# A change to a kernel

A Trainium2 kernel in raw Bass. Each change is traced through the code before it is run; then its result is given, and at the end why.

## The inputs

From the reference program:

~~~python
kernel_name = 'mk_decoder_postln_d4_seqx_r8_c3b6ec'
~~~

The reference program's inputs, by name, type and shape:

~~~text
x: float32 [8, 128, 256]
ctx_1024: float32 [8, 128, 128]
fside_BxSx2_0: float32 [8, 128, 2]
mask_BxS2_bf1: bool [8, 128]
L0_attn_Win: float32 [12320, 256]
L0_attn_Wout: float32 [256, 2048]
L0_attn_A_log: float32 [32]
L0_attn_dt_bias: float32 [32]
L0_attn_conv_w_x: float32 [32, 64, 4]
L0_attn_conv_w_b: float32 [32, 128, 4]
L0_attn_conv_w_c: float32 [32, 128, 4]
L0_xattn_Wq: float32 [256, 256]
L0_xattn_Wkv: float32 [128, 512]
L0_xattn_Wout: float32 [256, 256]
L0_xattn_bout: float32 [256]
L0_ffn_Wr: float32 [256, 8]
L0_ffn_br: float32 [8]
L0_ffn_Wd: float32 [8, 256, 16]
L0_ffn_bd: float32 [8, 16]
L0_ffn_Wu: float32 [8, 16, 256]
L0_ffn_bu: float32 [8, 256]
L1_attn_W_x: float32 [96, 256]
L1_attn_W_dt: float32 [256, 64]
L1_attn_b_dt: float32 [256]
L1_attn_A_log: float32 [256, 16]
L1_attn_D: float32 [256]
L1_xattn_Wq: float32 [256, 256]
L1_xattn_bq: float32 [256]
L1_xattn_Wk: float32 [128, 256]
L1_xattn_bk: float32 [256]
L1_xattn_Wv: float32 [128, 256]
L1_xattn_bv: float32 [256]
L1_xattn_Wkv_dca: float32 [128, 512]
L1_xattn_bkv_dca: float32 [512]
L1_xattn_qn_w: float32 [16]
L1_xattn_qn_b: float32 [16]
L1_xattn_kn_w: float32 [16]
L1_xattn_kn_b: float32 [16]
L1_xattn_kn_dca_w: float32 [16]
L1_xattn_kn_dca_b: float32 [16]
L1_xattn_Wo: float32 [256, 256]
L1_xattn_bo: float32 [256]
L1_ffn_w1: float32 [704, 256]
L1_ffn_w2: float32 [256, 704]
L1_ffn_w3: float32 [704, 256]
L2_attn_Wq: float32 [256, 256]
L2_attn_bq: float32 [256]
L2_attn_Wk: float32 [256, 256]
L2_attn_bk: float32 [256]
L2_attn_Wv: float32 [256, 256]
L2_attn_bv: float32 [256]
L2_attn_Wo: float32 [256, 256]
L2_attn_bo: float32 [256]
L2_xattn_Wq: float32 [256, 2048]
L2_xattn_Wk: float32 [128, 1024]
L2_xattn_Wv: float32 [128, 1024]
L2_xattn_Wo: float32 [2048, 256]
L2_ffn_weight: float32 [256, 256]
L2_ffn_scale: float32 [256]
L2_ffn_expert_masks: float32 [32, 256, 256]
L2_ffn_router_w: float32 [32, 256]
L3_attn_Wq: float32 [256, 256]
L3_attn_Wk: float32 [256, 256]
L3_attn_Wv: float32 [256, 256]
L3_attn_Wo: float32 [256, 256]
L3_xattn_Wq: float32 [256, 256]
L3_xattn_Wkv: float32 [128, 512]
L3_xattn_Wout: float32 [256, 256]
L3_xattn_bout: float32 [256]
L3_ffn_w_gate: float32 [704, 256]
L3_ffn_w_up: float32 [704, 256]
L3_ffn_w_down: float32 [256, 704]
L3_ffn_up_reorder_index: int32 [256]
L3_ffn_down_reorder_index: int32 [704]
~~~

## The kernel

This version passes the check below. Parts that the changes do not touch are left out, as marked.

~~~python
from collections import namedtuple
from contextlib import ExitStack
import numpy as np
import concourse.bass as bass
from concourse import mybir
F32 = mybir.dt.float32
F32R = mybir.dt.float32r
BF16 = mybir.dt.bfloat16
F16 = mybir.dt.float16
I32 = mybir.dt.int32
U16 = mybir.dt.uint16
ALU = mybir.AluOpType
ACT = mybir.ActivationFunctionType
AX = mybir.AxisListType
P = 128
B = 8
D = 256
DC = D // P
T = B * P
SSM_H = 32
# ... lines 21 to 28 left out
        self.sem = ctx.enter_context(nc.semaphore(name))
        self.base = 0
        self.here = 0
    def up(self, trips=1):
        self.here += trips
        return self.sem
    def at(self, n):
        return n + (self.base + CREDIT + 1)
# ... lines 37 to 39 left out
class Chain:
    def __init__(self, nc, ctx, name):
        self.sem = ctx.enter_context(nc.semaphore(name))
        self.n = 0
        self.loop = None
    def then(self, eng, ins):
        self.n += 1
        ins.then_inc(self.sem, 1)
        eng.wait_ge(self.sem, self.n if self.loop is None else self.loop + self.n)
    def enter(self, i, per_trip):
        self.before, self.per_trip = self.n, per_trip
        self.loop = i * per_trip
    def leave(self, trips):
        assert self.n - self.before == self.per_trip, (self.n - self.before, self.per_trip)
        self.n = self.before + trips * self.per_trip
        self.loop = None
def rows(a):
    k = a.shape[0] // P
    return a.reshape(k, P, -1).transpose(1, 0, 2).reshape(P, -1)
def tall(a):
    out = np.zeros((-(-a.shape[0] // P) * P, a.shape[1]), a.dtype)
    out[:a.shape[0]] = a
    return out
def padded(a):
# ... lines 64 to 69 stand in the diff
def column(v):
    return np.asarray(v).reshape(-1, P).T
def swap_pairs(w):
    n = w.shape[1]
    return w.reshape(w.shape[0], n // 2, 2)[:, :, ::-1].reshape(w.shape[0], n)
def pack_rope_attention(i, pre):
    wq, wkv = i[pre + "Wq"], i[pre + "Wkv"]
    wk, wv = wkv[:, :D], wkv[:, D:]
    return [("wq", rows(wq)), ("wq_swapped", rows(swap_pairs(wq))), ("wk", wk), ("wk_swapped", swap_pairs(wk)),
            ("wv", wv), ("wo", rows(i[pre + "Wout"])), ("bo", everywhere(i[pre + "bout"]))]
def pack_self_attention(i, pre, bias):
    out = [("wq", rows(i[pre + "Wq"].T)), ("wk", rows(i[pre + "Wk"].T)), ("wv", rows(i[pre + "Wv"].T)),
           ("wo", rows(i[pre + "Wo"].T))]
    if bias:
        out += [("bq", column(i[pre + "bq"])), ("bk", column(i[pre + "bk"])), ("bv", everywhere(i[pre + "bv"])),
                ("bo", everywhere(i[pre + "bo"]))]
# ... lines 86 to 88 left out
def pack(i, name):
    pre = name + "_"
    if name in ("L0_xattn", "L3_xattn"):
        return pack_rope_attention(i, pre)
    if name in ("L2_attn", "L3_attn"):
        return pack_self_attention(i, pre, name == "L2_attn")
    if name == "L0_attn":
        return [("wo", rows(i[pre + "Wout"].T)), ("w_dt", rows(i[pre + "Win"][-SSM_H:].T)), ("a_log", everywhere(i[pre + "A_log"])),
                ("dt_bias", everywhere(i[pre + "dt_bias"])),
                ("conv", np.stack([ssm_tiles(i[pre + "conv_w_x"], i[pre + "conv_w_b"], i[pre + "conv_w_c"])[h] for h in range(SSM_H // 2)], 1)
                 .reshape(P, -1))]
    if name == "L1_xattn":
        H, hd = 16, 16
        heads = lambda a: a.reshape(-1, H, 2 * hd)
        keys = lambda a: heads(a)[:, :, :hd].reshape(-1, D)
        values = lambda a: heads(a)[:, :, hd:].reshape(-1, D)
        w = np.concatenate([i[pre + "Wk"], i[pre + "Wv"]], axis=1)
        b = np.concatenate([i[pre + "bk"], i[pre + "bv"]])[None]
        w_dca, b_dca = i[pre + "Wkv_dca"], i[pre + "bkv_dca"][None]
        n = P - DCA
        none = np.zeros((1, D), b.dtype)
        by_token = lambda first, rest: np.concatenate([np.repeat(first, n, axis=0), np.repeat(rest, DCA, axis=0)])
        norm = [(k, np.tile(i[pre + k], P // hd)[:, None]) for k in ("qn_w", "qn_b", "kn_w", "kn_b", "kn_dca_w", "kn_dca_b")]
        return [("wq", rows(i[pre + "Wq"])), ("bq", everywhere(i[pre + "bq"])), ("wk", keys(w)), ("wv", values(w)),
                ("wk_dca", w_dca[:, :D]), ("wv_dca", w_dca[:, D:]), ("bk", by_token(keys(b), b_dca[:, :D])),
                ("bv", np.concatenate([by_token(values(b), none), by_token(none, b_dca[:, D:])], axis=1)),
                ("wo", rows(i[pre + "Wo"])), ("bo", everywhere(i[pre + "bo"])), *norm]
    if name == "L2_xattn":
        by_head = lambda a: a.reshape(a.shape[0], -1, P).transpose(2, 1, 0).reshape(P, -1)
        return [("wq", by_head(i[pre + "Wq"])), ("wk", by_head(i[pre + "Wk"])), ("wv", by_head(i[pre + "Wv"])), ("wo", rows(i[pre + "Wo"]))]
    if name == "L0_ffn":
# ... lines 120 to 126 stand in the diff
        return [("wx_dt", rows(wx[:, :RANK])), ("wx_bc", rows(np.concatenate([bc, bc, bc], axis=1))), ("w_dt", i[pre + "W_dt"].T),
                ("b_dt", column(i[pre + "b_dt"])), ("a_log", rows(i[pre + "A_log"])), ("d", column(i[pre + "D"]))]
    if name == "L1_ffn":
        return [("up", np.concatenate([rows(i[pre + "w1"].T), rows(i[pre + "w3"].T)], axis=1)),
                ("down", rows(tall(i[pre + "w2"].T)))]
    if name == "L2_ffn":
        return [("router", rows(i[pre + "router_w"].T)), ("weight", rows(i[pre + "weight"].T)), ("scale", everywhere(i[pre + "scale"]))]
    if name == "L3_ffn":
        return [("gate", rows(tall(i[pre + "w_gate"]))), ("up", rows(tall(i[pre + "w_up"]))), ("down", rows(i[pre + "w_down"])),
                ("count", everywhere(np.arange(HID, dtype=np.float32)))]
    return []
def ssm_tiles(x, b, c):
    n = SSM_H // 2
    x = x.reshape(n, 1, P, -1)
    b, c = b.reshape(n, 2, P, -1), c.reshape(n, 2, P, -1)
    return np.concatenate([x, b, c], axis=1).transpose(0, 2, 1, 3)
def ssm_weights(w):
    n = SSM_H // 2
    wx, wz, wb, wc, _ = np.split(w, np.cumsum([SSM_H * 64, SSM_H * 64, SSM_H * P, SSM_H * P]))
    tiles = ssm_tiles(wx, wb, wc).transpose(0, 3, 2, 1).reshape(n, D, 5 * P)
    z = wz.reshape(n, P, D).transpose(0, 2, 1)
    tiles = np.concatenate([tiles, np.zeros_like(z)], axis=2).reshape(n, DC, P, 2, 3 * P).transpose(0, 3, 2, 1, 4)
    return tiles, wz.T.reshape(DC, P, 4, 4 * P).transpose(2, 1, 0, 3)
# ... lines 150 to 181 left out
    at, out = 0, {}
# ... lines 183 to 204 left out
class Program:
    def __init__(self, nc, dram, layouts, out, ctx):
        self.nc, self.dram, self.layouts, self.out = nc, dram, layouts, out
        sb = lambda name, shape, dt=F32: ctx.enter_context(nc.sbuf_tensor(name, shape, dt))
        self.psum = ctx.enter_context(nc.psum_tensor("psum", [P, 8 * 512], F32))
        self.bank = [self.psum[:, n * 512:(n + 1) * 512] for n in range(8)]
# ... lines 211 to 225 left out
    def c(self, name):
        at, n = self.layouts["const"][0][name]
        return self.const[:, at:at + n]
    def c16(self, name):
        at, n = CONST16[name]
        return self.const16[:, at:at + n]
    def w(self, name):
        at, n = self.layouts[SUBLAYERS[self.sub]][0][name]
        return self.arena[self.sub % 2][:, at:at + n]
    def wc(self, name, chunks):
        return self.w(name).rearrange("p (k n) -> p k n", k=chunks)
# ... lines 237 to 248 left out
    def _(sync):
        for sig in p.signals.values():
            sync.sem_inc(sig.sem, CREDIT)
def load_inputs(p, x, const):
    nc, s = p.nc, p.s
    with nc.Block(no_gpsimd_drain=True) as block:
        @block.sync
        def _(sync):
            for dst, src in ((p.X[:, :, :], x), (p.const[:, :], const)):
                sync.dma_start(dst, src).then_inc(s.loaded.up(16), 16)
            n = p.layouts[SUBLAYERS[p.sub]][1]
            if n:
                sync.dma_start(p.arena[p.sub % 2][:, :n], p.dram[SUBLAYERS[p.sub]]).then_inc(s.loaded.up(16), 16)
            sync.wait_ge(s.loaded.sem, s.loaded.at(s.loaded.here - 1))
# ... lines 263 to 267 left out
            nc.vector.tensor_copy(p.c16("ident"), p.c("ident"))
# ... lines 269 to 279 left out
        def _(pe):
            for b in range(B):
                for c in range(DC):
                    ins = nc.tensor.transpose(p.bank[b // 2][:, (b % 2 * DC + c) * P:(b % 2 * DC + c + 1) * P],
                                              p.X[:, b, c * P:(c + 1) * P], p.c("ident"))
                if b % 2:
                    ins.then_inc(s.xT_psum.up(), 1)
        @block.scalar
        def _(act):
            for j in range(B // 2):
                act.wait_ge(s.xT_psum.sem, s.xT_psum.at(j))
                xT_out(nc.scalar.copy, p, j, p.bank[j])
    p.close()
def xT_out(copy, p, j, bank):
    dst = p.XT[:, :, 2 * j * P:(2 * j + 2) * P].rearrange("p c (b t) -> p b c t", b=2)
    return copy(dst, bank[:, :].rearrange("p (b c t) -> p b c t", b=2, c=DC))
def epilogue(p, O=None, y=None, bias=None, last=False):
    nc, s, bank = p.nc, p.s, p.bank
    with ExitStack() as ctx, nc.Block(no_gpsimd_drain=True) as block:
        sb = lambda name, shape, dt=F32: ctx.enter_context(nc.sbuf_tensor(f"{name}_{p.sub}", shape, dt))
        OT = sb("OT", [P, B, DC, P]) if O is not None else None
# ... lines 301 to 304 left out
        added = sb("added", [P, B, D]) if y is not None or O is not None else None
        J = B // 2
        @block.sync
        def _(sync):
            if p.weights_total is not None:
                sync.wait_ge(s.weights_loaded.sem, p.weights_total)
            if last:
                for j in range(J):
                    sync.wait_ge(s.x_ready.sem, s.x_ready.at(j))
                    sync.dma_start(p.out[:, 2 * j:2 * j + 2, :], p.X[:, 2 * j:2 * j + 2, :]).then_inc(s.stored.up(16), 16)
                sync.wait_ge(s.stored.sem, s.stored.at(s.stored.here - 1))
        @block.tensor
        def _(pe):
            for j in range(J + 1):
                if O is not None and j < J:
                    for b in (2 * j, 2 * j + 1):
                        for c in range(DC):
                            k = b % 2 * DC + c
                            ins = nc.tensor.transpose(bank[4 + j][:, k * P:(k + 1) * P], O[:, b, c * P:(c + 1) * P],
                                                      p.c("ident"))
                    ins.then_inc(s.oT_psum.up(), 1)
# ... lines 326 to 339 stand in the diff
                    pe.wait_ge(s.x_ready.sem, s.x_ready.at(j))
                    for b in (2 * j, 2 * j + 1):
                        for c in range(DC):
                            k = b % 2 * DC + c
                            ins = nc.tensor.transpose(bank[4 + j][:, k * P:(k + 1) * P], p.X[:, b, c * P:(c + 1) * P],
                                                      p.c("ident"))
                    ins.then_inc(s.xT_psum.up(), 1)
        @block.scalar
        def _(act):
            if O is not None:
                for j in range(J):
                    act.wait_ge(s.oT_psum.sem, s.oT_psum.at(j))
                    nc.scalar.copy(OT[:, 2 * j:2 * j + 2, :, :].rearrange("p b c t -> p (b c t)"), bank[4 + j][:, :]
                                   ).then_inc(s.oT_ready.up(), 1)
            for j in range(J + 2):
# ... lines 355 to 358 left out
                if j >= 2 and not last:
                    act.wait_ge(s.xT_psum.sem, s.xT_psum.at(j - 2))
                    xT_out(nc.scalar.copy, p, j - 2, bank[4 + j - 2])
# ... lines 362 to 388 left out
        def _(pool):
            if bias is not None:
                both = bias.rearrange("p (o n) -> p o n", o=1).broadcast_to([P, 2, D])
                for j in range(J):
                    nc.gpsimd.tensor_tensor(p.X[:, 2 * j:2 * j + 2, :], p.X[:, 2 * j:2 * j + 2, :], both, ALU.add
                                            ).then_inc(s.bias_added.up(), 1)
# ... lines 395 to 400 left out
        for kind, _, eng in kinds:
# ... lines 402 to 413 left out
def project(p, QT, KT, V, rope, cross, scale, biased, heads):
    nc, s, bank = p.nc, p.s, p.bank
# ... lines 416 to 423 left out
    tiles = Tiles(p, kinds)
    with ExitStack() as ctx, nc.Block(no_gpsimd_drain=True) as block:
# ... lines 426 to 431 left out
        def _(pool):
            nc.gpsimd.memset(by_head[:, :, :, 0, hd], 1.0)
            nc.gpsimd.memset(V[:, :, heads * (hd + 1):], 0.0)
        @block.sync
        def _(sync):
            p.load_next(sync)
# ... lines 438 to 455 left out
        def _(act):
            for n, name, k in tiles.of("act"):
                act.wait_ge(s.tile_ready.sem, s.tile_ready.at(n))
                if name == "wv":
                    ins = nc.scalar.copy(values(k), of_head(bank[n % 8][:, :]))
                else:
                    dst = (QT if name == "wq" else KT)[:, k[0], k[1] * 512:(k[1] + 1) * 512]
                    ins = nc.scalar.mul(dst, bank[n % 8][:, :], scale if name == "wq" else 1.0)
                ins.then_inc(s.tile_out_act.up(), 1)
        @block.vector
        def _(dve):
            for n, name, k in tiles.of("dve"):
# ... lines 468 to 476 left out
                dst = (QT if name[:2] == "wq" else KT)[:, k[0], half]
# ... lines 478 to 490 left out
def attend(p, QT, KT, V, O, heads, causal=False, parts=((0, P),), beside=None):
    nc, s, bank = p.nc, p.s, p.bank
# ... lines 493 to 502 left out
    with ExitStack() as ctx, nc.Block(no_gpsimd_drain=True) as block:
        sb = lambda name, shape, dt=F32: ctx.enter_context(nc.sbuf_tensor(f"{name}_{p.sub}", shape, dt))
# ... lines 505 to 515 left out
        half = sb("half", [P, 2, D]) if np_ == 2 else None
# ... lines 517 to 521 left out
        group = lambda r: slice(32 * r, 32 * r + 32)
        @block.sync
        def _(sync):
            sync.dma_start(pick_bits[:, :], p.dram["pick"][:, (np_ - 1) * 4 * P:np_ * 4 * P]).then_inc(s.loaded.up(16), 16)
        @block.gpsimd
        def _(pool):
            nc.gpsimd.memset(pieces[:, :, :], 0.0).then_inc(s.values_spread.up(), 1)
            for b in range(B):
# ... lines 530 to 533 left out
                for c in range(DC):
                    ins = nc.gpsimd.tensor_tensor(K1[:, b % 2, c, :, :], KT[:, c:c + 1, t].broadcast_to([P, per_row, P]),
                                                  within.rearrange("p (h o) -> p h o", o=1).broadcast_to([P, per_row, P]), ALU.mult)
                    ins.then_inc(s.operands_ready.up(), 1)
# ... lines 538 to 542 left out
        def _(pe):
            def score(u, r):
                b, c0 = u // per_b, (u % per_b) * span
                if r == 0:
                    pe.wait_ge(s.operands_ready.sem, s.operands_ready.at(b * DC + c0 + span - 1))
# ... lines 548 to 560 left out
                    ins = nc.tensor.matmul(score_bank(r)[:, :], p.c16("ident"), p.c16("after_row"), start=False, stop=True)
                ins.then_inc(s.scores_ready.up(), 1)
            def turn_limits(u):
                pe.wait_ge(s.limits_ready.sem, s.limits_ready.at(u))
                nc.tensor.transpose(turned, pieces[:, u % 2, :], p.c16("ident")).then_inc(s.limitsT_psum.up(), 1)
# ... lines 566 to 577 left out
                        nc.tensor.matmul(exponents[r][:, :], p.c16("ident"), p.c16("before_row"), start=False, stop=False)
# ... lines 579 to 607 left out
                        ins = nc.tensor.transpose(turned_bank(k)[:, slot * P:(slot + 1) * P], heads_read[:, u % 2, k, slot, :], p.c("ident"))
# ... lines 609 to 635 left out
        def _(act):
            nc.scalar.preload_act_table(ACT.Exp)
            def copy_read(u):
                for k in range(np_):
# ... lines 640 to 642 left out
                    nc.scalar.copy(heads_read[:, u % 2, k, :, :].rearrange("p h q -> p (h q)"), raw_bank(k)[:, :]).then_inc(s.read_copied.up(), 1)
            for u in range(U + 2):
                if u < U:
                    act.wait_ge(s.limitsT_psum.sem, s.limitsT_psum.at(u))
                    nc.scalar.copy(piecesT[:, u % 2, :], turned).then_inc(s.limitsT_ready.up(), 1)
                if u >= 2 and np_ == 1:
                    copy_read(u - 2)
                if u < U:
# ... lines 651 to 653 left out
                    for k in range(2):
                        nc.scalar.activation(PT[:, u % 2, 2 * k:2 * k + 2, :, :].rearrange("p r h q -> p (r h q)"),
                                             p.psum[:, (2 + 2 * k) * 512:(4 + 2 * k) * 512], ACT.Exp).then_inc(s.probs_ready.up(), 1)
# ... lines 657 to 705 left out
    nc, s, bank = p.nc, p.s, p.bank
    with ExitStack() as ctx, nc.Block(no_gpsimd_drain=True) as block:
        sb = lambda name, shape, dt=F32: ctx.enter_context(nc.sbuf_tensor(name, shape, dt))
# ... lines 709 to 712 left out
        def _(sync):
            sync.dma_start(position[:, :], pos).then_inc(s.loaded.up(16), 16)
            sync.dma_start(p.ctxT[:, :], ctxT).then_inc(s.weights_loaded.up(16), 16)
            sync.wait_ge(s.weights_loaded.sem, s.weights_loaded.at(15))
        @block.tensor
        def _(pe):
            pe.wait_ge(s.loaded.sem, s.loaded.at(15))
            for half in range(2):
                ins = nc.tensor.matmul(bank[half][:, :], p.c("angle")[0:2, :], position[:, half * 512:(half + 1) * 512],
                                       start=True, stop=True)
            ins.then_inc(s.tile_ready.up(), 1)
# ... lines 724 to 737 left out
        def _(act):
            act.wait_ge(s.x_ready.sem, s.x_ready.at(0))
            nc.scalar.activation(p.sin[:, :], angle[:, :], ACT.Sin)
            nc.scalar.activation(p.cos[:, :], turns[:, :], ACT.Sin, bias=p.tiny[:, 2:3], scale=-1.0)
    p.close()
def attention_sublayer(p, heads, rope=False, cross=False, biased=False, causal=False):
    nc = p.nc
    with ExitStack() as ctx:
        sb = lambda name, shape, dt=F32: ctx.enter_context(nc.sbuf_tensor(f"{name}_{p.sub}", shape, dt))
        QT, KT, V = sb("QT", [P, DC, T]), sb("KT", [P, DC, T]), sb("V", [P, B, D + heads + 32])
        O = sb("O", [P, B, D])
# ... lines 749 to 751 left out
def two_part_attention(p):
    nc, s, bank = p.nc, p.s, p.bank
    H, hd = 16, 16
    n_main = P - DCA
    with ExitStack() as ctx:
        sb = lambda name, shape, dt=F32: ctx.enter_context(nc.sbuf_tensor(f"{name}_{p.sub}", shape, dt))
        QT, KT, V = sb("QT", [P, DC, T]), sb("KT", [P, DC, T]), sb("V", [P, B, 2 * (D + H) + 32])
        O = sb("O", [P, B, D])
        ternary = p.ternary
        with ExitStack() as inner:
# ... lines 762 to 771 left out
            with nc.Block(no_gpsimd_drain=True) as block:
                @block.sync
                def _(sync):
                    p.load_next(sync)
                @block.gpsimd
                def _(pool):
# ... lines 778 to 784 left out
                    nc.gpsimd.tensor_copy(token(ctx_dca)[:, :, n_main:], token(p.ctxT)[:, :, n_main:]
                                          ).then_inc(s.operands_ready.up(), 1)
                @block.tensor
                def _(pe):
                    wq = p.wc("wq", DC)
                    for n, (kind, k) in enumerate(tiles):
                        if n >= 8:
                            pe.wait_ge(s.tile_out_dve.sem, s.tile_out_dve.at(n - 8))
                        if kind == "k" and k == 0:
                            pe.wait_ge(s.operands_ready.sem, s.operands_ready.at(0))
                        for b in ((k,) if kind == "v" else (2 * k, 2 * k + 1)):
                            t = slice(b * P, (b + 1) * P)
                            dst = bank[n % 8][:, b % 2 * D:(b % 2 + 1) * D]
# ... lines 798 to 824 left out
            with nc.Block(no_gpsimd_drain=True) as block:
                @block.vector
                def _(dve):
# ... lines 828 to 849 left out
                    for j in range(B // 2):
                        dve.wait_ge(s.xT_psum.sem, s.xT_psum.at(B // 2 + j))
                        dst, src = transposed(1, j)
# ... lines 853 to 857 left out
                def _(act):
# ... lines 859 to 868 left out
                    for j in range(B // 2):
                        act.wait_ge(s.xT_psum.sem, s.xT_psum.at(j))
                        dst, src = transposed(0, j)
# ... lines 872 to 883 left out
                                ins = nc.tensor.transpose(bank[n][:, at * P:(at + 1) * P], raw[k][:, b, c * P:(c + 1) * P], p.c("ident"))
# ... lines 885 to 888 left out
def grouped_attention(p):
    nc, s, bank = p.nc, p.s, p.bank
    H, KV = 16, 8
    G = H // 4
    N = B * G
    with ExitStack() as ctx:
        sb = lambda name, shape, dt=F32: ctx.enter_context(nc.sbuf_tensor(name, shape, dt))
# ... lines 896 to 905 left out
        sums = sb("sums_g", [P, 2, 4])
# ... lines 907 to 909 left out
        OT = sb("OT_g", [P, 2, 4, P])
# ... lines 911 to 916 left out
        wo = p.wc("wo", H)
# ... lines 918 to 922 left out
        with nc.Block(no_gpsimd_drain=True) as block:
            @block.sync
            def _(sync):
                sync.dma_start(mask_u8[:, :], p.dram["mask_columns"]).then_inc(s.loaded.up(16), 16)
                sync.dma_start(row_u8[:, :], p.dram["mask_row"]).then_inc(s.loaded.up(16), 16)
                sync.dma_start(values[:, :, :], p.dram["ctx_rows"]).then_inc(s.loaded.up(16), 16)
            @block.gpsimd
            def _(pool):
                pool.wait_ge(s.loaded.sem, s.loaded.at(47))
                p.pool_chain.then(pool, nc.gpsimd.tensor_copy(mask[:, :], mask_u8[:, :]))
                nc.gpsimd.tensor_scalar(neg_row[:, :], row_u8[:, :], 1.0, -NEG, ALU.subtract, ALU.mult).then_inc(s.masked_ready.up(), 1)
                nc.gpsimd.tensor_tensor(values[:, :, :], values[:, :, :], mask[:, :].rearrange("p (b o) -> p b o", o=1).broadcast_to([P, B, P]), ALU.mult
                                        ).then_inc(s.operands_ready.up(), 1)
            @block.tensor
            def _(pe):
# ... lines 938 to 944 left out
                pe.wait_ge(s.operands_ready.sem, s.operands_ready.at(0))
# ... lines 946 to 954 left out
            def _(act):
                nc.scalar.copy(XT_hi[:, :, :], p.XT[:, :, :]).then_inc(s.x_ready.up(), 1)
                for j in range(H // 2):
                    act.wait_ge(s.tile_ready.sem, s.tile_ready.at(j))
                    nc.scalar.activation(M[:, 0, 2 * j:2 * j + 2, :, :].rearrange("p h c n -> p (h c n)"), bank[j][:, :], ACT.Copy, scale=scale
                                         ).then_inc(s.tile_out_act.up(), 1)
                for j in range(0, H // 2, 2):
                    act.wait_ge(s.tile_ready.sem, s.tile_ready.at(H // 2 + j))
                    nc.scalar.copy(onward[:, 2 * j:2 * j + 2, :].rearrange("p h n -> p (h n)"), bank[j][:, :])
# ... lines 964 to 976 left out
        with nc.Block(no_gpsimd_drain=True) as block:
            @block.sync
            def _(sync):
                p.load_next(sync)
                for n, (at, cols, _, _, _) in enumerate(fp8.jobs):
                    if n >= 2:
                        sync.wait_ge(s.wq_ready.sem, s.wq_ready.at(n - 2))
                    sync.dma_start(stage[:, n % 2, :cols], p.dram["L3_ffn"][:, at:at + cols]).then_inc(staged[n % 2].up(16), 16)
# ... lines 985 to 1014 left out
                        ins = nc.tensor.transpose(psumT[n % 2][:, h * P:(h + 1) * P], probs[:, n % 2, h, :], p.c("ident"))
# ... lines 1016 to 1044 left out
            def _(act):
                nc.scalar.preload_act_table(ACT.Exp)
                for n in range(N + 3):
# ... lines 1048 to 1055 left out
                    if n >= 3:
# ... lines 1057 to 1059 left out
                        nc.scalar.copy(OT[:, (n - 3) % 2, :, :].rearrange("p h t -> p (h t)"), psumO[(n - 3) % 2][:, :]).then_inc(s.oT_ready.up(), 1)
# ... lines 1061 to 1111 left out
        sb = lambda name, shape, dt=F32: ctx.enter_context(p.nc.sbuf_tensor(name, shape, dt))
        where = p.layouts["L3_ffn"][0]
        self.jobs, self.at, total = [], [], 0
# ... lines 1115 to 1128 left out
    then = lambda ins: p.dve_chain.then(dve, ins)
# ... lines 1130 to 1135 left out
def quantise_x(p, dve, fp8, xq, xtop, xby, xback, v, big, inv):
    nc = p.nc
    then = lambda ins: p.dve_chain.then(dve, ins)
# ... lines 1139 to 1146 left out
    for lo in (0, 4):
# ... lines 1148 to 1151 left out
        dst = xq[:, rows_, :].rearrange("p b n -> p (b n)")
# ... lines 1153 to 1159 left out
        sb = lambda name, shape, dt=F32: ctx.enter_context(p.nc.sbuf_tensor(name, shape, dt))
# ... lines 1161 to 1163 left out
        self.sums, self.scale, self.inv = sb("abs_sums", [P, 3]), sb("weight_scale", [P, 3]), sb("weight_inv", [P, 3])
        sub = SUBLAYERS.index("L1_ffn")
        of = lambda name: p.arena[sub % 2][:, p.layouts["L1_ffn"][0][name][0]:sum(p.layouts["L1_ffn"][0][name])]
# ... lines 1167 to 1173 left out
        then = lambda ins: self.p.dve_chain.then(dve, ins)
# ... lines 1175 to 1180 left out
def fp8_weights(p, up16, down16, spread, then_x):
    nc, s, bank = p.nc, p.s, p.bank
    jobs, top = p.fp8.jobs, p.fp8.top
    with ExitStack() as ctx, nc.Block(no_gpsimd_drain=True) as block:
        sb = lambda name, shape, dt=F32: ctx.enter_context(nc.sbuf_tensor(name, shape, dt))
# ... lines 1186 to 1192 left out
        def _(sync):
            sync.dma_start(index[:, :], p.dram["down_index"]).then_inc(s.loaded.up(16), 16)
        @block.vector
        def _(dve):
            then = lambda ins: p.dve_chain.then(dve, ins)
            for n, (_, _, K, _, _) in enumerate(jobs):
                nc.vector.tensor_scalar(diag[:K, n, :], p.c("ident")[:K, :], top[:K, n:n + 1], None, ALU.mult).then_inc(s.wq_ready.up(), 1)
            dve.wait_ge(s.loaded.sem, s.loaded.at(15))
            then(nc.vector.tensor_copy(indexf[:, :], index[:, :]))
            for c in range(HC):
                ins = nc.vector.tensor_scalar(perm[:KH[c], c, :], p.w("count")[:KH[c], :], indexf[:KH[c], c:c + 1], None, ALU.is_equal)
            ins.then_inc(s.operands_ready.up(), 1)
            then_x(dve)
        @block.tensor
        def _(pe):
# ... lines 1208 to 1213 left out
                    ins = nc.tensor.transpose(wide(n % 2)[:m, k * P:k * P + K], p.fp8.of(n)[:, k * P:k * P + m], p.c16("ident")[:K, :K])
                ins.then_inc(s.wT_psum.up(), 1)
            pe.wait_ge(s.wT_ready.sem, s.wT_ready.at(len(jobs) - 1))
            pe.wait_ge(s.operands_ready.sem, s.operands_ready.at(0))
# ... lines 1218 to 1240 left out
    nc, s, bank = p.nc, p.s, p.bank
    with ExitStack() as ctx:
        sb = lambda name, shape, dt=F32: ctx.enter_context(nc.sbuf_tensor(f"{name}_{p.sub}", shape, dt))
# ... lines 1244 to 1253 left out
        up = sb("up", [P, 2, HID])
# ... lines 1255 to 1270 left out
                def _(sync):
                    p.load_next(sync)
                @block.vector
                def _(dve):
                    then_x(dve)
# ... lines 1276 to 1304 left out
                            ins = nc.tensor.transpose(wide(6 + r)[:KH[c], c * P:(c + 1) * P], hq[:, r, c * P:c * P + KH[c]], p.c16("ident"))
# ... lines 1306 to 1389 left out
def state_space(p):
    nc, s, bank = p.nc, p.s, p.bank
    PAIRS, TILES, TAPS = SSM_H // 2, 5, 4
    weights_here = (s.weights0, s.weights1)
    with ExitStack() as ctx:
        sb = lambda name, shape, dt=F32: ctx.enter_context(nc.sbuf_tensor("ssm_" + name, shape, dt))
        gated = sb("gated", [P, PAIRS, T])
        at = p.layouts[SUBLAYERS[p.sub + 1]][1]
# ... lines 1398 to 1405 left out
        with ExitStack() as inner:
# ... lines 1407 to 1431 left out
            with ExitStack() as first, nc.Block(no_gpsimd_drain=True) as block:
# ... lines 1433 to 1437 left out
                def _(sync):
                    for g in range(4):
                        landed = s.loaded if g == 0 else s.weights0
                        sync.dma_start(z_raw[g].rearrange("p (c n) -> p c n", c=DC), p.dram["ssm_z"][g]).then_inc(landed.up(16), 16)
                    p.load_next(sync)
# ... lines 1443 to 1487 left out
                def _(act):
                    nc.scalar.copy(XT_hi[:, :, :], p.XT[:, :, :]).then_inc(s.x_ready.up(), 1)
                    nc.scalar.activation(a[:, :], p.w("a_log"), ACT.Exp).then_inc(s.exp_ready.up(), 1)
                    act.wait_ge(s.loaded.sem, s.loaded.at(15))
                    nc.scalar.copy(z_split[0][0][:, :], z_raw[0]).then_inc(s.hq_ready.up(), 1)
# ... lines 1493 to 1500 left out
                def _(dve):
# ... lines 1502 to 1520 left out
                    R = SSM_H
# ... lines 1522 to 1542 left out
            with nc.Block(no_gpsimd_drain=True) as block:
# ... lines 1544 to 1593 left out
                def _(pe):
# ... lines 1595 to 1598 left out
                    def step(m, r, has_a, has_b, has_next, trips):
# ... lines 1600 to 1608 left out
                        def decay_sums(pair_m, g):
                            half, head = g // 2, g % 2
                            R = 3 * SSM_H
                            to = decay_bank(g)
                            pick = lambda sign: third[:R, sign, bass.ds(pair_m * 2 + head, 1)].broadcast_to([R, P])
                            nc.tensor.matmul(to[:, :], p.c16("ident"), p.c16("before_row"), start=True, stop=False)
# ... lines 1615 to 1638 left out
                                ins = nc.tensor.transpose(bank[6 + half][:, b % 4 * P:(b % 4 + 1) * P], xs[:, b * P:(b + 1) * P], p.c("ident"))
# ... lines 1640 to 1676 left out
                def _(act):
                    def step(m, r, has_a, has_b, has_next, trips):
# ... lines 1679 to 1683 left out
                        def silu(m, r, tile):
# ... lines 1685 to 1687 left out
                            dst = xs[:, :] if tile == 0 else bc[r][tile - 1][:, :]
                            nc.scalar.activation(dst, conv[:, (r + tile) % 2, :], ACT.Silu).then_inc(s.conv_silu.up(trips), 1)
# ... lines 1690 to 1713 left out
                        if has_b:
                            act.wait_ge(s.y_part.sem, s.y_part.at(m * 4 + -1))
                            act.wait_ge(s.gated_ready.sem, s.gated_ready.at(m + -2))
                            nc.scalar.copy(y_copy[:, :], p.psum[:, 4 * 512:6 * 512]).then_inc(s.y_copied.up(trips), 1)
                            act.wait_ge(s.squares_summed.sem, s.squares_summed.at(m + -2))
                            nc.scalar.activation(square[:, :], p.psum[:, 4 * 512:6 * 512], ACT.Square).then_inc(s.square_ready.up(trips), 1)
# ... lines 1720 to 1784 left out
        zeros = sb("zeros", [P, 512], BF16)
        wo = p.wc("wo", PAIRS)
        turned = lambda n: p.psum[:, (4 + 2 * (n % 2)) * 512:(6 + 2 * (n % 2)) * 512]
        with nc.Block(no_gpsimd_drain=True) as block:
            @block.gpsimd
            def _(pool):
                two = p.c("ones").rearrange("p (o n) -> p o n", o=1).broadcast_to([P, 2, P])
                halves = lambda a: a.rearrange("p (o n) -> p o n", o=2)
                for n in range(PAIRS):
                    if n >= 2:
                        pool.wait_ge(s.pv_done.sem, s.pv_done.at(n - 2))
                    p.pool_chain.then(pool, nc.gpsimd.tensor_tensor(halves(wo_part[0][:, n % 2, :]), halves(wo[:, n, :]), two, ALU.mult))
                    nc.gpsimd.tensor_tensor(wo_part[1][:, n % 2, :], wo[:, n, :], wo_part[0][:, n % 2, :].bitcast(F32), ALU.subtract
                                            ).then_inc(s.split_ready.up(), 1)
            @block.vector
            def _(dve):
                then = lambda ins: p.dve_chain.then(dve, ins)
                nc.vector.memset(zeros[:, :], 0.0).then_inc(s.added.up(), 1)
# ... lines 1803 to 1806 left out
                def scale(n):
                    if n >= 2:
                        dve.wait_ge(s.oT_psum.sem, s.oT_psum.at(n - 2))
                    nc.vector.tensor_tensor(
                        scaled[:, n % 2, :].rearrange("p (k n) -> p k n", n=64), gated[:, n, :].rearrange("p (k n) -> p k n", n=64),
                        squares[:, n, :].rearrange("p (k o) -> p k o", o=1).broadcast_to([P, 2 * B, 64]), ALU.mult).then_inc(s.scaled_ready.up(), 1)
# ... lines 1813 to 1829 left out
                        nc.tensor.matmul(bank[b // 2][:, at:at + P], p.XT[:, c, b * P:(b + 1) * P], p.c("ident"), start=(at == 0), stop=False)
# ... lines 1831 to 1835 left out
                        ins = nc.tensor.transpose(turned(n)[:, b * P:(b + 1) * P], scaled[:, n % 2, b * P:(b + 1) * P], p.c("ident"))
# ... lines 1837 to 1850 left out
                    ins = nc.tensor.matmul(bank[j][:, :], p.c16("ident"), zeros[:, :], start=False, stop=True)
                ins.then_inc(s.y_ready.up(), 1)
            @block.scalar
            def _(act):
                act.wait_ge(s.moments_ready.sem, s.moments_ready.at(0))
                nc.scalar.activation(squares[:, :, :], squares[:, :, :], ACT.Sqrt).then_inc(s.deviation_ready.up(), 1)
                for n in range(PAIRS):
                    act.wait_ge(s.oT_psum.sem, s.oT_psum.at(n))
                    if n >= 2:
                        act.wait_ge(s.pv_done.sem, s.pv_done.at(n - 2))
                    nc.scalar.copy(scaledT[0][:, n % 2, :, :].rearrange("p b t -> p (b t)"), turned(n)).then_inc(s.oT_ready.up(), 1)
                act.wait_ge(s.y_ready.sem, s.y_ready.at(0))
                nc.scalar.copy(p.X[:, :, :].rearrange("p b n -> p (b n)"), p.psum[:, 0:4 * 512])
        p.close()
        epilogue(p, last=p.last)
def low_rank_experts(p):
    nc, s, bank = p.nc, p.s, p.bank
    E, R, K = 8, 16, 2
    BONUS = 3.0 * (1.0 - 1 / 625)
    with ExitStack() as ctx:
        sb = lambda name, shape, dt=F32: ctx.enter_context(nc.sbuf_tensor(name, shape, dt))
        logits = sb("logits", [P, B, E])
        gates = sb("gates", [P, B, E])
        small = sb("gate_small", [P, B])
        above = sb("above", [P, B, E, E])
        same = sb("same", [P, B, E, E])
# ... lines 1877 to 1887 stand in the diff
            @block.tensor
            def _(pe):
                for b in range(B):
                    for c in range(DC):
                        ins = nc.tensor.matmul(bank[0][:, b * E:(b + 1) * E], p.XT[:, c, b * P:(b + 1) * P], wr[:, c, :],
                                               start=(c == 0), stop=(c == DC - 1))
                ins.then_inc(s.tile_ready.up(), 1)
                for b in range(B):
                    for c in range(DC):
                        ins = nc.tensor.matmul(bank[1 + b // 4][:, b % 4 * P:(b % 4 + 1) * P], p.XT[:, c, b * P:(b + 1) * P], wd[:, c, :],
# ... lines 1898 to 1905 stand in the diff
                    ins = nc.tensor.transpose(bank[5 + b // 4][:, b % 4 * P:(b % 4 + 1) * P], h[:, b, :], p.c("ident"))
                ins.then_inc(s.hT_psum.up(), 1)
            @block.scalar
            def _(act):
# ... lines 1910 to 1916 stand in the diff
            def _(dve):
                then = lambda ins: p.dve_chain.then(dve, ins)
                dve.wait_ge(s.tile_ready.sem, s.tile_ready.at(0))
                then(nc.vector.tensor_tensor(logits[:, :, :], bank[0][:, :B * E].rearrange("p (b e) -> p b e", b=B),
                                             row("br").broadcast_to([P, B, E]), ALU.add))
                then(nc.vector.tensor_scalar(logits[:, :, :], logits[:, :, :], BONUS, None, ALU.add))
                then(nc.vector.tensor_reduce(small[:, :], logits[:, :, :], AX.X, ALU.max))
                nc.vector.tensor_tensor(logits[:, :, :], logits[:, :, :], over_last(small[:, :]), ALU.subtract
                                        ).then_inc(s.dt_ready.up(), 1)
                dve.wait_ge(s.exp_ready.sem, s.exp_ready.at(0))
# ... lines 1927 to 1938 stand in the diff
                then(nc.vector.tensor_reduce(rank[:, :, :], same[:, :, :, :], AX.X, ALU.add))
# ... lines 1940 to 1958 stand in the diff
    E = 32
    mask_loaded = (s.mask_loaded0, s.mask_loaded1, s.mask_loaded2, s.mask_loaded3)
    with ExitStack() as ctx:
        sb = lambda name, shape, dt=F32: ctx.enter_context(nc.sbuf_tensor(name, shape, dt))
        x16 = sb("x16", [P, 2, DC, T], F16)
        ternary = sb("ternary", [P, DC * D], F16)
        gates = sb("gates32", [P, E, B])
        acc = sb("acc32", [P, B, D])
        mask = sb("expert_mask", [P, 4, DC * D])
        expert = sb("expert", [P, 2, DC, D], F16)
        gate = sb("gate_now", [P, 2, B])
        over_last = lambda a: a.rearrange("p (b o) -> p b o", o=1).broadcast_to([P, B, E])
        with ExitStack() as inner, nc.Block(no_gpsimd_drain=True) as block:
            sb2 = lambda name, shape, dt=F32: inner.enter_context(nc.sbuf_tensor(name, shape, dt))
            logits = sb2("logits32", [P, B, E])
            probs = sb2("probs32", [P, B, E])
# ... lines 1975 to 1977 left out
            router = p.wc("router", DC)
            @block.sync
            def _(sync):
                p.load_next(sync)
            @block.tensor
            def _(pe):
                for b in range(B):
                    for c in range(DC):
                        ins = nc.tensor.matmul(bank[0][:, b * E:(b + 1) * E], p.XT[:, c, b * P:(b + 1) * P], router[:, c, :],
                                               start=(c == 0), stop=(c == DC - 1))
                ins.then_inc(s.tile_ready.up(), 1)
            @block.scalar
            def _(act):
                act.wait_ge(s.dt_ready.sem, s.dt_ready.at(0))
                nc.scalar.activation(probs[:, :, :], logits[:, :, :], ACT.Exp).then_inc(s.exp_ready.up(), 1)
            @block.vector
            def _(dve):
# ... lines 1995 to 1998 left out
                nc.vector.tensor_tensor(logits[:, :, :], scores, over_last(top[:, :]), ALU.subtract).then_inc(s.dt_ready.up(), 1)
# ... lines 2000 to 2020 left out
            def _(sync):
                with sync.Fori(0, trips) as i:
                    for r in range(4):
                        sync.wait_ge(s.expert_ready.sem, s.expert_ready.at(i * 4 + (r - 4)))
                        sync.dma_start(mask[:, r, :], p.dram["expert_masks"][bass.ds(i * 4 + r, 1), :, :, :].rearrange(
                            "o p c n -> (o p) (c n)")).then_inc(mask_loaded[r].up(16 * trips), 16)
# ... lines 2027 to 2051 left out
            def _(dve):
                with dve.Fori(0, trips) as i:
                    for r in range(4):
                        e = i * 4 + r
                        for b in range(B):
                            dve.wait_ge(s.product_ready.sem, s.product_ready.at(e * B + b))
                            dve.wait_ge(s.product_taken.sem, s.product_taken.at(e * B + (b - B)))
                            nc.vector.scalar_tensor_tensor(acc[:, b, :], bank[b][:, :D], gate[:, r % 2, b:b + 1], acc[:, b, :],
                                                           ALU.mult, ALU.add).then_inc(s.product_taken.up(trips), 1)
# ... lines 2061 to 2063 left out
            def _(dve):
                scale = p.w("scale").rearrange("p (o n) -> p o n", o=1).broadcast_to([P, B, D])
                p.dve_chain.then(dve, nc.vector.tensor_tensor(acc[:, :, :], acc[:, :, :], scale, ALU.mult))
                nc.vector.tensor_tensor(p.X[:, :, :], p.X[:, :, :], acc[:, :, :], ALU.add)
        p.close()
        epilogue(p, last=p.last)
def selective_scan(p):
    nc, s, bank = p.nc, p.s, p.bank
    with ExitStack() as ctx:
        sb = lambda name, shape, dt=F32: ctx.enter_context(nc.sbuf_tensor(name, shape, dt))
# ... lines 2074 to 2087 left out
        with ExitStack() as inner, nc.Block(no_gpsimd_drain=True) as block:
# ... lines 2089 to 2092 left out
            def _(sync):
                p.load_next(sync)
# ... lines 2095 to 2114 left out
                        nc.tensor.matmul(bank[2 * c + half][:, :], p.c("ident"), read[:, 0, c, cols(half)], start=True, stop=False)
            @block.gpsimd
            def _(pool):
                nc.gpsimd.tensor_copy(selector[:, :, :], p.c("third")[:96, :2 * NS].rearrange("p (n o) -> p n o", o=1).broadcast_to([96, 2 * NS, P])
                                      )
                nc.gpsimd.tensor_tensor(read[:, 0, :, :], p.XT[:, :, :], p.w("d").rearrange("p (c o) -> p c o", o=1).broadcast_to([P, DC, T]),
                                        ALU.mult).then_inc(s.selector_ready.up(), 1)
            @block.scalar
            def _(act):
                then = lambda ins: p.act_chain.then(act, ins)
                act.wait_ge(s.tile_ready.sem, s.tile_ready.at(0))
                nc.scalar.copy(dt_in[:, :], p.psum[:RANK, 0:T]).then_inc(s.dt_ready.up(), 1)
                then(nc.scalar.activation(a[:, :, :].rearrange("p c n -> p (c n)"), p.w("a_log"), ACT.Exp))
                then(nc.scalar.mul(a[:, :, :], a[:, :, :], -1.0))
                softplus_act(p, act, state[:, :, :])
                nc.scalar.preload_act_table(ACT.Exp)
# ... lines 2131 to 2151 left out
        with nc.Block(no_gpsimd_drain=True) as block:
            trips = NS // 2
            @block.gpsimd
            def _(pool):
                with pool.Fori(0, trips) as i:
                    for r in range(2):
                        n = i * 2 + r
                        for c in range(DC):
                            if c == 0:
                                pool.wait_ge(s.b_ready.sem, s.b_ready.at(n))
                            pool.wait_ge(s.state_ready.sem, s.state_ready.at(n * 2 + (c - 2)))
                            nc.gpsimd.tensor_tensor(fed[:, c, :], dtx[:, c, :], b_all[:, r, :], ALU.mult).then_inc(s.input_ready.up(trips), 1)
# ... lines 2164 to 2178 left out
                            ins = nc.tensor.matmul(bank[2 * c + half][:, :], p.c("ident"), read[:, r, c, cols(half)], start=False, stop=False)
# ... lines 2180 to 2193 left out
                        ins = nc.tensor.matmul(bank[2 * c + half][:, :], p.c("ident"), p.XT[:, c, cols(half)], start=False, stop=True)
                ins.then_inc(s.y_ready.up(), 1)
            @block.scalar
            def _(act):
                with act.Fori(0, trips) as i:
                    for r in range(2):
# ... lines 2200 to 2202 left out
                        nc.scalar.copy(b_all[:, r, :], p.psum[:, 4 * 512:6 * 512]).then_inc(s.b_ready.up(trips), 1)
# ... lines 2204 to 2231 left out
            def _(pe):
                for b in range(B):
                    for c in range(DC):
                        k = b % 2 * DC + c
                        ins = nc.tensor.transpose(bank[b // 2][:, k * P:(k + 1) * P], xy[:, c, b * P:(b + 1) * P], p.c("ident"))
                    if b % 2:
                        ins.then_inc(s.xT_psum.up(), 1)
            @block.scalar
            def _(act):
                for j in range(B // 2):
                    act.wait_ge(s.xT_psum.sem, s.xT_psum.at(j))
                    nc.scalar.copy(p.X[:, 2 * j:2 * j + 2, :].rearrange("p b n -> p (b n)"), bank[j][:, :])
# ... lines 2244 to 2260 left out
    then = lambda ins: p.dve_chain.then(dve, ins)
# ... lines 2262 to 2316 left out
~~~

## The check

Each version is built for the chip and then run in the instruction-level simulator with its race detector on. The run must end, and the outputs must be finite and agree with the reference within bounds. A version can fail by a data race, a semaphore race, a deadlock, NaN or inf, wrong values, a read of memory that it has not written, or a refusal by the build. The simulator fills memory that was never written with NaN and refuses most reads of bytes that still belong to an earlier tile.

## Change 1, to the kernel above

~~~diff
--- before.py
+++ after.py
@@ -64,6 +64,8 @@
     out = np.zeros((P, a.shape[1]), a.dtype)
     out[:a.shape[0]] = a
     return out
+def four_rows(a):
+    return np.concatenate([np.concatenate([a, np.zeros((32 - len(a), a.shape[1]), a.dtype)])] * 4)
 def everywhere(v):
     v = np.asarray(v).reshape(1, -1)
     return np.broadcast_to(v, (P, v.shape[1]))
@@ -120,7 +122,7 @@
         E, _, R = i[pre + "Wd"].shape
         return [("wr", rows(i[pre + "Wr"])), ("br", everywhere(i[pre + "br"])),
                 ("wd", rows(i[pre + "Wd"].transpose(1, 0, 2).reshape(D, E * R))), ("bd", everywhere(i[pre + "bd"])),
-                ("wu", i[pre + "Wu"].reshape(E * R, D)), ("bu", i[pre + "bu"])]
+                ("wu", i[pre + "Wu"].reshape(E * R, D)), ("bu", four_rows(i[pre + "bu"]))]
     if name == "L1_attn":
         wx = i[pre + "W_x"].T
         bc = wx[:, RANK:]
@@ -326,14 +328,13 @@
                 if j and (O is not None or y is not None):
                     if O is not None:
                         pe.wait_ge(s.oT_ready.sem, s.oT_ready.at(j - 1))
-                    for b in (2 * j - 2, 2 * j - 1):
-                        dst = bank[j - 1][:, b % 2 * D:(b % 2 + 1) * D]
-                        if y is not None:
-                            ins = y(b, dst)
-                        else:
-                            wo = p.wc("wo", DC)
+                    if y is not None:
+                        ins = y(j - 1, bank)
+                    else:
+                        wo = p.wc("wo", DC)
+                        for b in (2 * j - 2, 2 * j - 1):
                             for c in range(DC):
-                                ins = nc.tensor.matmul(dst, OT[:, b, c, :], wo[:, c, :], start=(c == 0), stop=(c == DC - 1))
+                                ins = nc.tensor.matmul(bank[j - 1][:, b % 2 * D:(b % 2 + 1) * D], OT[:, b, c, :], wo[:, c, :], start=(c == 0), stop=(c == DC - 1))
                     ins.then_inc(s.y_ready.up(), 1)
             if not last:
                 for j in range(J):
@@ -1877,11 +1878,15 @@
         rank = sb("rank", [P, B, E])
         h = sb("h_experts", [P, B, E * R])
         hT = sb("hT_experts", [P, B, P])
-        gatesT = sb("gatesT", [E, T])
+        spaced = sb("gates_spaced", [P, 2, B // 2, 32])
+        gatesT = sb("gatesT", [P, 2, P])
         wr, wd = p.wc("wr", DC), p.wc("wd", DC)
         over_last = lambda a: a.rearrange("p (b o) -> p b o", o=1).broadcast_to([P, B, E])
         row = lambda name: p.w(name).rearrange("p (o n) -> p o n", o=1)
         with nc.Block(no_gpsimd_drain=True) as block:
+            @block.gpsimd
+            def _(pool):
+                nc.gpsimd.memset(spaced[:, :, :, :], 0.0).then_inc(s.operands_ready.up(), 1)
             @block.sync
             def _(sync):
                 p.load_next(sync)
@@ -1898,8 +1903,9 @@
                                                start=(c == 0), stop=(c == DC - 1))
                 ins.then_inc(s.tile_ready.up(), 1)
                 pe.wait_ge(s.gates_ready.sem, s.gates_ready.at(0))
-                for b in range(B):
-                    ins = nc.tensor.transpose(bank[3 + b // 4][:E, b % 4 * P:(b % 4 + 1) * P], gates[:, b, :], p.c("ident"))
+                for half in range(2):
+                    ins = nc.tensor.transpose(bank[3][:, half * P:(half + 1) * P], spaced[:, half, :, :].rearrange("p j e -> p (j e)"),
+                                              p.c("ident"))
                 ins.then_inc(s.hT_psum.up(), 1)
                 pe.wait_ge(s.h_ready.sem, s.h_ready.at(0))
                 for b in range(B):
@@ -1910,7 +1916,7 @@
                 act.wait_ge(s.dt_ready.sem, s.dt_ready.at(0))
                 nc.scalar.activation(gates[:, :, :], logits[:, :, :], ACT.Exp).then_inc(s.exp_ready.up(), 1)
                 act.wait_ge(s.hT_psum.sem, s.hT_psum.at(0))
-                nc.scalar.copy(gatesT[:, :], p.psum[:E, 3 * 512:5 * 512])
+                nc.scalar.copy(gatesT[:, :, :].rearrange("p h t -> p (h t)"), bank[3][:, :2 * P])
                 act.wait_ge(s.hT_psum.sem, s.hT_psum.at(1))
                 nc.scalar.copy(hT[:, :, :].rearrange("p b t -> p (b t)"), p.psum[:, 5 * 512:7 * 512])
             @block.vector
@@ -1927,12 +1933,10 @@
                 then(nc.vector.tensor_reduce(small[:, :], gates[:, :, :], AX.X, ALU.add))
                 then(nc.vector.reciprocal(small[:, :], small[:, :]))
                 then(nc.vector.tensor_tensor(gates[:, :, :], gates[:, :, :], over_last(small[:, :]), ALU.mult))
-                for b in range(B):
-                    other = gates[:, b, :].rearrange("p (o e) -> p o e", o=1).broadcast_to([P, E, E])
-                    own = gates[:, b, :].rearrange("p (e o) -> p e o", o=1).broadcast_to([P, E, E])
-                    nc.vector.tensor_tensor(above[:, b, :, :], other, own, ALU.is_gt)
-                    ins = nc.vector.tensor_tensor(same[:, b, :, :], other, own, ALU.is_equal)
-                then(ins)
+                other = gates[:, :, :].rearrange("p b (o e) -> p b o e", o=1).broadcast_to([P, B, E, E])
+                own = gates[:, :, :].rearrange("p b (e o) -> p b e o", o=1).broadcast_to([P, B, E, E])
+                nc.vector.tensor_tensor(above[:, :, :, :], other, own, ALU.is_gt)
+                then(nc.vector.tensor_tensor(same[:, :, :, :], other, own, ALU.is_equal))
                 flat = lambda a: a[:, :, :, :].rearrange("p b e f -> p b (e f)")
                 then(nc.vector.tensor_tensor(flat(same), flat(same), p.c("earlier8").rearrange("p (o n) -> p o n", o=1).broadcast_to([P, B, E * E]), ALU.mult))
                 then(nc.vector.tensor_tensor(flat(same), flat(same), flat(above), ALU.add))
@@ -1940,19 +1944,31 @@
                 then(nc.vector.scalar_tensor_tensor(gates[:, :, :], rank[:, :, :], float(K), gates[:, :, :], ALU.is_lt, ALU.mult))
                 then(nc.vector.tensor_reduce(small[:, :], gates[:, :, :], AX.X, ALU.add))
                 then(nc.vector.reciprocal(small[:, :], small[:, :]))
-                nc.vector.tensor_tensor(gates[:, :, :], gates[:, :, :], over_last(small[:, :]), ALU.mult
+                dve.wait_ge(s.operands_ready.sem, s.operands_ready.at(0))
+                pairs = lambda a: a.rearrange("p (j k) e -> p j k e", k=2)
+                nc.vector.tensor_tensor(spaced[:, :, :, :E].rearrange("p k j e -> p j k e"), pairs(gates[:, :, :]), pairs(over_last(small[:, :])), ALU.mult
                                         ).then_inc(s.gates_ready.up(), 1)
+                then(nc.vector.tensor_tensor(gates[:, :, :], gates[:, :, :], over_last(small[:, :]), ALU.mult))
                 dve.wait_ge(s.tile_ready.sem, s.tile_ready.at(1))
-                dve.wait_ge(s.gates_ready.sem, s.gates_ready.at(0))
                 then(nc.vector.tensor_tensor(h[:, :, :], p.psum[:, 512:3 * 512].rearrange("p (b n) -> p b n", b=B),
                                              row("bd").broadcast_to([P, B, E * R]), ALU.add))
                 he = h[:, :, :].rearrange("p b (e r) -> p (b e) r", e=E)
                 nc.vector.scalar_tensor_tensor(he, he, 0.0, gates[:, :, :].rearrange("p b (e o) -> p (b e) o", o=1)
                                                .broadcast_to([P, B * E, R]), ALU.max, ALU.mult).then_inc(s.h_ready.up(), 1)
         p.close()
-        def y(b, dst):
-            nc.tensor.matmul(dst, hT[:, b, :], p.w("wu"), start=True, stop=False)
-            return nc.tensor.matmul(dst, gatesT[:, b * P:(b + 1) * P], p.w("bu")[:E, :], start=False, stop=True)
+        def y(j, bank):
+            def hidden(j, k):
+                nc.tensor.matmul(bank[j][:, k * D:(k + 1) * D], hT[:, 2 * j + k, :], p.w("wu"), start=(k == 0), stop=False)
+            def biases(j, k):
+                group = slice(32 * j, 32 * j + 32)
+                return nc.tensor.matmul(bank[j][:, k * D:(k + 1) * D], gatesT[group, k, :], p.w("bu")[group, :], start=False, stop=(k == 1))
+            if j % 2:
+                return biases(j, 1)
+            for n in range(4):
+                hidden(j + n // 2, n % 2)
+            biases(j, 0)
+            biases(j + 1, 0)
+            return biases(j, 1)
         epilogue(p, y=y, last=p.last)
 def masked_experts(p):
     nc, s, bank = p.nc, p.s, p.bank
~~~

### Trace

1. The diff by hunk.
 - `four_rows` is a new host helper that pads an array to 32 rows and stacks four copies.
 - The L0_ffn pack sends `bu` through `four_rows`.
 - `epilogue`, tensor engine: `y` is now called once per pair as `y(j - 1, bank)`. The `wo` path keeps its loop over b.
 - `low_rank_experts`: new `spaced` [P,2,4,32], `gatesT` becomes [P,2,P], and a gpsimd memset increments `operands_ready`.
 - Tensor engine: two transposes into `bank[3]` replace eight into banks 3 and 4.
 - Scalar engine: the copy of `gatesT` reads `bank[3][:, :2 * P]`.
 - Vector engine: `above` and `same` are built by one instruction each.
 - Vector engine: the last gate product is written to `spaced` and then again in place, and the wait on `gates_ready` is gone.
 - `y` is rewritten with `hidden` and `biases`, over banks 0 to 3 and row groups 32j.

2. Host packing. `bu` was read as `p.w("bu")[:E, :]`, so it is [8, D]. `32 - len(a)` is 24 rows of zeros, giving [32, D], and four copies give [128, D]. The column count stays D, so the layout offsets do not move. Group j holds bias rows 32j to 32j+7 and zeros in the other 24. The helper `padded` has `out[:a.shape[0]] = a`, which takes 128 rows.

3. Space. `spaced` takes 2·4·32·4 = 1024 bytes per partition. `gatesT` falls from T·4 = 4096 to 2·128·4 = 1024. The total falls by 2048 bytes.

4. First writes of `spaced`. `nc.gpsimd.memset(spaced[:, :, :, :], 0.0).then_inc(s.operands_ready.up(), 1)` fills all 256 columns. The vector write waits `s.operands_ready.at(0)`, the first increment of that signal in this block, and no other increment of it appears in the function. The tensor engine reads after `gates_ready`, which the vector write raises after that wait. The memset is therefore ordered before the read transitively, and the columns 8 to 31 of each group are zeros rather than NaN. GpSimd touches SBUF only.

5. Does the spaced product use legal operands and put values in the right places? Output `spaced[:, :, :, :E].rearrange("p k j e -> p j k e")` is [P,4,2,8] with steps 32, 128, 1. `pairs(gates)` is [P,4,2,8] with steps 16, 8, 1, and `pairs(over_last(small))` has steps 2, 1, 0. Block b = 2j+k lands at k·128 + 32j + e. For b=0 that is column 0, for b=5 (j=2, k=1) column 192, for b=7 column 224. The output needs three element dimensions. The Trainium skill's DVE scalar-operand page gives the tensor_tensor layout as three 3-D patterns, and its SBUF page keeps partitions out of the step/count pairs, so three element dimensions fit.

6. The merged comparisons. `other` has steps 8, 0, 1 and `own` has 8, 1, 0 over [P,8,8,8]; both fit three element dimensions. For b=0, row e, column f: `other` is gates[f], `own` is gates[e], as in the removed loop; b=7 starts at element 56. `above` carries no increment of its own, but the next instruction waits on the chain increment of `same`, issued after `above` on the strictly FIFO vector queue. The later read of `above` comes after that wait and a further one.

7. In-place gates after `spaced`. The first product reads `gates` and writes `spaced`; the next writes `gates` with no wait between them. Can the second overwrite what the first has not read? Both walk `gates` in linear order (16j+8k+e), and the later instruction's reads and writes likely stay behind the earlier one's reads. The stale-data warning concerns read after write, and the second instruction reads nothing that the first wrote. `small` is only read. This is a write after read in one queue with no wait between the two; the values likely hold.

8. The removed `dve.wait_ge(s.gates_ready.sem, ...)`. It used to order the in-place product before `he`. That product now goes through `then`, which increments `dve_chain` and waits at once. The read of `gates` in `he` follows. The replacement covers the dependency.

9. Transposes and copy. Each half transposes `spaced[:, half]` as a contiguous [128,128] fp32 into `bank[3]` columns 0–127 and 128–255. All 128 output partitions are written. The second carries `hT_psum`, number 0, and the scalar copy waits `at(0)` and reads exactly 256 columns. The tensor engine goes on to banks 5 and 6, so no bank is shared with that read. `gatesT[32j+e, k, t]` is the gate of token t of block 2j+k. The hT count stays: first increment 0, second 1.

10. `y` by hand. The epilogue calls j = 1 to 4, hence `y(0)` to `y(3)`.
 - `y(0)`: hidden bank 0 columns 0–255 with start, bank 0 columns 256–511 without, bank 1 likewise; then biases(0,0), biases(1,0), biases(0,1).
 - `y(1)`: biases(1,1).
 - `y(2)`: the same for banks 2 and 3, ending with biases(2,1).
 - `y(3)`: biases(3,1).
 Each of the eight blocks gets one hidden product and one bias product. `hT[:, 2 * j + k, :]` under `hidden(j + n // 2, n % 2)` covers blocks 0–3, then 4–7.

11. Written bits. `hidden(j,0)` with start clears the bits of the whole 2 KiB bank in all four quadrants and sets columns 0–255. `hidden(j,1)` without start meets clear bits and overwrites columns 256–511. No further start is issued in that bank, so both bias products find set bits and add. The former order of two starts in a bank is gone, and no partial sum is lost. The first half's last product has `stop=False`; the skill's PSUM page says `last_mm` has no observable effect and allows synchronised reads inside a group. The last product in each bank does carry stop.

12. Row groups. `biases(j,k)` uses partitions 32j to 32j+31 of both `gatesT` and `bu`, so both operands start at 0, 32, 64 or 96, legal row tiles. Could two row tiles meet in one bank? Bank j only ever receives row tile j from biases: biases(0,0) goes to bank 0, biases(1,0) to bank 1, biases(0,1) to bank 0, biases(1,1) to bank 1. The neighbours with different row groups write different banks. The hidden products use all 128 rows, so they overlap every row group instead of being a disjoint tile.

13. `y_ready`. For j=0 the increment rides on biases(0,1), the last write to bank 0; matmuls complete in program order on TensorE, so the full sum of bank 0 is there. For j=1 it rides on biases(1,1), last in bank 1. While the reader has bank 0, the tensor engine writes bank 1, then 2 and 3. Early writing of bank j+1 meets no reader, since its increment comes later. One increment per pair remains, four in all. The lines of the vector reader are left out; they are untouched.

14. The `wo` path. For `y` None the destination, operands and flags match the removed lines. Other callers passing `y` would need the new signature; some call lines are left out, and every printed one that passes `y` is the changed one.

15. Weighing. The riskiest new access is the pair of row-tiled bias products accumulating into banks opened by full-row products; it closes on `start=(k == 0)` and on `group` being tied to the bank number. Residual doubt lies in the same-engine write after read of step 7, in how unfinished groups are treated at a read, and in unseen callers. No step found a fault, so the forecast is a pass.

Verdict before the run: it passes the check (chance of passing: 82 in 100).

### Result

The version passed the check. It also gave the right result on a Trainium2 chip.

## Why change 1 passed

A near version failed with a data race:

~~~text
PsumBankConflict: PSUM bank conflict (core 0): PE WRITE(psum) and the earlier PE WRITE(psum) both use PSUM bank 0, partitions 0-31, and nothing orders them: the earlier instruction is PE instruction #3611 and engine PE is only synchronized with PE instructions through #3608. PSUM collision: two Tensor Engine matmuls from different row tiles (stationary operands at SBUF partitions 0 and 32, tiling mode 32x128) write the same PSUM bank quadrant (partitions 0-127 and 0-127) without ordering. The PE array runs different row tiles of one tiling mode concurrently; on trn2 this is NRT error 1004 (PSUM_COLLISION) at 4 or more fp32 columns per matmul and silently wrong sums at 1-2 columns.
[cut]
~~~

From that version to this one (the hunks that bear on the fault; one other is left out):

~~~diff
--- before.py
+++ after.py
@@ -330,5 +330,5 @@
                         pe.wait_ge(s.oT_ready.sem, s.oT_ready.at(j - 1))
                     if y is not None:
-                        ins = y(j - 1, bank[j - 1])
+                        ins = y(j - 1, bank)
                     else:
                         wo = p.wc("wo", DC)
@@ -1879,5 +1879,5 @@
         h = sb("h_experts", [P, B, E * R])
         hT = sb("hT_experts", [P, B, P])
-        spaced = sb("gates_spaced", [P, B, 32])
+        spaced = sb("gates_spaced", [P, 2, B // 2, 32])
         gatesT = sb("gatesT", [P, 2, P])
         wr, wd = p.wc("wr", DC), p.wc("wd", DC)
@@ -1905,5 +1905,5 @@
                 pe.wait_ge(s.gates_ready.sem, s.gates_ready.at(0))
                 for half in range(2):
-                    ins = nc.tensor.transpose(bank[3][:, half * P:(half + 1) * P], spaced[:, 4 * half:4 * half + 4, :].rearrange("p b e -> p (b e)"),
+                    ins = nc.tensor.transpose(bank[3][:, half * P:(half + 1) * P], spaced[:, half, :, :].rearrange("p j e -> p (j e)"),
                                               p.c("ident"))
                 ins.then_inc(s.hT_psum.up(), 1)
@@ -1946,5 +1946,6 @@
                 then(nc.vector.reciprocal(small[:, :], small[:, :]))
                 dve.wait_ge(s.operands_ready.sem, s.operands_ready.at(0))
-                nc.vector.tensor_tensor(spaced[:, :, :E], gates[:, :, :], over_last(small[:, :]), ALU.mult
+                pairs = lambda a: a.rearrange("p (j k) e -> p j k e", k=2)
+                nc.vector.tensor_tensor(spaced[:, :, :, :E].rearrange("p k j e -> p j k e"), pairs(gates[:, :, :]), pairs(over_last(small[:, :])), ALU.mult
                                         ).then_inc(s.gates_ready.up(), 1)
                 then(nc.vector.tensor_tensor(gates[:, :, :], gates[:, :, :], over_last(small[:, :]), ALU.mult))
@@ -1957,11 +1958,16 @@
         p.close()
         def y(j, bank):
-            for k in range(2):
-                nc.tensor.matmul(bank[:, k * D:(k + 1) * D], hT[:, 2 * j + k, :], p.w("wu"), start=(k == 0), stop=False)
-            for k in range(2):
-                half, q = divmod(2 * j + k, 4)
-                group = slice(32 * q, 32 * q + 32)
-                ins = nc.tensor.matmul(bank[:, k * D:(k + 1) * D], gatesT[group, half, :], p.w("bu")[group, :], start=False, stop=(k == 1))
-            return ins
+            def hidden(j, k):
+                nc.tensor.matmul(bank[j][:, k * D:(k + 1) * D], hT[:, 2 * j + k, :], p.w("wu"), start=(k == 0), stop=False)
+            def biases(j, k):
+                group = slice(32 * j, 32 * j + 32)
+                return nc.tensor.matmul(bank[j][:, k * D:(k + 1) * D], gatesT[group, k, :], p.w("bu")[group, :], start=False, stop=(k == 1))
+            if j % 2:
+                return biases(j, 1)
+            for n in range(4):
+                hidden(j + n // 2, n % 2)
+            biases(j, 0)
+            biases(j + 1, 0)
+            return biases(j, 1)
         epilogue(p, y=y, last=p.last)
 def masked_experts(p):
~~~

The place most likely to break is the bias product. It uses 32 rows, so its operands start at partitions 0, 32, 64 or 96 and it runs as a row tile. The rule comes from the message, and the PSUM page agrees: two different row tiles of one tiling mode must not write one PSUM bank quadrant unordered.

The line that keeps it right is `group = slice(32 * j, 32 * j + 32)`, written to `bank[j]`. Bank 0 receives only the tile at 0, bank 1 only 32, bank 2 only 64, bank 3 only 96. The layout that permits it is the `spaced` product rearranged `"p k j e -> p j k e"`, which puts block 2j+k in group j of half k.

In the near version `half, q = divmod(2 * j + k, 4)` gave the two halves of one bank different groups: for j=0, q is 0 and then 1, both into bank 0, issued back to back. The message names bank 0 with stationary operands at partitions 0 and 32, tiling mode 32x128, which fits that pair.

For even j, the new order also puts biases(j + 1, 0), in another bank, between the two bias products of bank j, which share a row tile.

The trace in hindsight. The forecast was right. Step 12 decided it: it listed the bias products by bank and found one row tile per bank, the very property the near version lacks. Step 11 covered the written bits, with one start per bank. Step 7 left a doubt about the write after read on the vector queue, and step 15 one about reading a bank whose first half ends on a product with `stop=False` (step 11); the pass and the right result on the chip settle the second for this kernel. Step 14 rested partly on left-out call lines, and step 13 on the left-out vector reader; the clean run settles these too.

To carry over. When small-K matmuls are moved to separate 32-row groups, list the row group of each write to each PSUM bank, and check that no bank quadrant receives two different row tiles of one tiling mode with nothing ordering them.
